# A change to a kernel

A Trainium2 kernel in Tile for eight cores. Each change is traced through the code before it is run; then its result is given, and at the end why.

## The inputs

From the reference program:

~~~python
kernel_name = 'mk_hybrid_d1_jaxref_r8_6378d1'
~~~

The reference program's inputs, by name, type and shape, before any split over the cores:

~~~text
L0_attn_a_x: bfloat16 [2, 1024, 512]
L0_attn_a_bv_q: bfloat16 [4, 128]
L0_attn_a_bv_k: bfloat16 [4, 128]
L0_attn_a_bv_v: bfloat16 [4, 128]
L0_attn_b_Wqkv: bfloat16 [512, 544]
L0_attn_b_Wo: bfloat16 [512, 512]
L0_ffn_weight: bfloat16 [512, 512]
L0_ffn_bias: bfloat16 [512]
L0_ffn_gate_w: bfloat16 [8, 512]
L0_ffn_in_channel_scale: bfloat16 [8, 512]
L0_ffn_out_channel_scale: bfloat16 [8, 512]
~~~

## The kernel

This version passes the check below. Parts that the changes do not touch are left out, as marked.

~~~python
import numpy as np
import ml_dtypes
import concourse.bass as bass
from concourse import mybir
BF = mybir.dt.bfloat16
F32 = mybir.dt.float32
I32 = mybir.dt.int32
AF = mybir.ActivationFunctionType
OP = mybir.AluOpType
AX = mybir.AxisListType
EPS = 1e-5
NEG = -1e30
QLIM2 = 225.0
KLIM2 = 16.0
GROUPS = [list(range(8))]
def input_shard_spec():
    return {"L0_attn_a_x": ("core_a", None, None)}
def _tables():
    bf = ml_dtypes.bfloat16
    own = np.zeros((8, 128, 800), np.float32)
    for pid in range(8):
        j = pid % 4
# ... lines 23 to 38 left out
    rr = np.zeros((128, 4, 32))
# ... lines 40 to 47 left out
    sm = np.zeros((128, 8, 128))
# ... lines 49 to 75 left out
def kernel(tc, ins, outs):
# ... lines 77 to 90 left out
    ) as pgen:
        pidg = nc.gpsimd.partition_id()
        own = sb.tile([128, 800], BF, name="own")
        nc.gpsimd.dma_start(out=own[:], in_=own_d[bass.ds(pidg, 1)].squeeze(0))
        pidv = nc.vector.partition_id()
        b4v = nc.vector.snap((pidv // 4) * 4)
        jv = nc.vector.snap(pidv % 4)
        pida = nc.scalar.partition_id()
        b4a = nc.scalar.snap((pida // 4) * 4)
        x = sb.tile([128, 8, 512], BF, name="x")
        com = sb.tile([128, 4356], BF, name="com")
        xr = x_in[0].rearrange("(n p) d -> p n d", p=128)
        nc.sync.dma_start(out=x[:, 0:1], in_=xr[:, 0:1])
        nc.scalar.dma_start(out=x[:, 1:2], in_=xr[:, 1:2])
        nc.sync.dma_start(out=x[:, 2:4], in_=xr[:, 2:4])
        nc.scalar.dma_start(out=com[:, 0:260], in_=com_d[:, 0:260])
        idf = sb.tile([128, 130], F32, name="idf")
        bvr = sb.tile([4, 3, 128], BF, name="bvr")
        for i, k in enumerate("qkv"):
            nc.sync.dma_start(out=bvr[:, i], in_=ins["L0_attn_a_bv_" + k][:, :])
        nc.scalar.dma_start(out=idf[:], in_=idf_d[:, :])
        gwr = sb.tile([8, 512], BF, name="gwr")
        nc.sync.dma_start(out=gwr[:], in_=ins["L0_ffn_gate_w"][:, :])
        nc.sync.dma_start(out=x[:, 4:6], in_=xr[:, 4:6])
        nc.sync.dma_start(out=x[:, 6:8], in_=xr[:, 6:8])
        wraw = sb.tile([128, 4, 512], BF, name="wraw")
        nc.sync.dma_start(out=wraw[:], in_=ins["L0_ffn_weight"][:, :].rearrange("(n p) d -> p n d", p=128))
        wqr = sb.tile([128, 4, 544], BF, name="wqr")
        nc.sync.dma_start(out=wqr[:], in_=ins["L0_attn_b_Wqkv"][:, :].rearrange("(n p) d -> p n d", p=128))
        bir = sb.tile([4, 128], BF, name="bir")
        nc.sync.dma_start(out=bir[:], in_=ins["L0_ffn_bias"][:].rearrange("(b p) -> b p", b=4))
        ics = sb.tile([8, 512], BF, name="ics")
        nc.sync.dma_start(out=ics[:], in_=ins["L0_ffn_in_channel_scale"][:, :])
        ocs = sb.tile([8, 512], BF, name="ocs")
        nc.sync.dma_start(out=ocs[:], in_=ins["L0_ffn_out_channel_scale"][:, :])
        nc.sync.dma_start(out=com[:, 260:4356], in_=com_d[:, 260:4356])
        wo = sb.tile([128, 4, 512], BF, name="wo")
        nc.sync.dma_start(out=wo[:], in_=ins["L0_attn_b_Wo"][:, :].rearrange("(n p) c -> p n c", p=128))
        bib = sb.tile([128, 512], BF, name="bib")
        nc.sync.dma_start(out=bib[:], in_=ins["L0_ffn_bias"][:].partition_broadcast(128))
        ident = com[:, 0:128]
        RM = com[:, 128:256].rearrange("p (a b) -> p a b", a=4)
        gsel = com[:, 256:260]
        KC = com[:, 260:1284].rearrange("p (k c) -> p k c", k=8)
        QC = com[:, 1284:3332].rearrange("p (f m q) -> p f m q", f=2, m=8)
        SELM = com[0:32, 3332:4356].rearrange("p (m c) -> p m c", m=8)
        SEL = own[:, 0:32]
        LB = own[:, 32:160]
        LA = own[:, 160:288]
        MASKN = own[:, 288:800]
        nhalf = sb.tile([128, 8], F32, name="nhalf")
        nc.gpsimd.memset(nhalf[:], -0.5)
        onesb = sb.tile([128, 128], BF, name="onesb")
        nc.vector.memset(onesb[:], 1.0)
        ones512 = sb.tile([128, 128], BF, name="ones512")
        nc.vector.memset(ones512[:], 1.0 / 512.0)
        onesf = sb.tile([128, 1], F32, name="onesf")
        nc.vector.memset(onesf[:], 1.0)
        wqp = sb.tile([128, 4, 32, 32], BF, name="wqp")
        wkv = sb.tile([128, 4, 4, 32], BF, name="wkv")
        kvc = sb.tile([128, 4, 32], BF, name="kvc")
        rmask = idf[:, 128:129]
        kmask = idf[:, 129:130]
        VA = sb.tile([128, 8, 32], BF, name="VA")
        nc.gpsimd.memset(VA[:], 1.0)
        wz = sb.tile([128, 512], BF, name="wz")
        nc.vector.memset(wz[:], 0.0)
        scratch = pav.tile([128, 512], F32, name="scratch", tag="av")
        def warm(n, src):
            for _ in range(n):
                nc.tensor.matmul(scratch[:], lhsT=wz[:, 0:128], rhs=src, start=True, stop=True)
        def gen(shape, dt=F32, name="g"):
            return pgen.tile(shape, dt, name=name, tag="gen")
        xn = sb.tile([128, 8, 512], BF, name="xn")
        kT = sb.tile([128, 4, 8, 128], BF, name="kT")
        qT = sb.tile([128, 4, 2, 128], BF, name="qT")
        xqT = sb.tile([128, 4, 2, 128], BF, name="xqT")
        ab = sb.tile([4, 3], F32, name="ab")
        bsg = sb.tile([4, 3, 128], F32, name="bsg")
        cT = sb.tile([128, 3, 4], F32, name="cT")
        tiny = sb.tile([4, 1], F32, name="tiny")
        nc.vector.memset(tiny[:], 1.2e-38)
        al4 = sb.tile([4, 3, 4], F32, name="al4")
        def binds():
            nc.scalar.activation(bsg[:], bvr[:], AF.Sign, bias=tiny[:])
            junk = sb.tile([4, 128], F32, name="junk")
            for i in range(3):
# ... lines 178 to 188 left out
        SC = 4.0 * 128 ** (-0.5) / 2.0
        def ln0(hf):
            st = []
            for t2 in range(0, 4, 2):
                bs = wk.tile([128, 2, 6], F32, name="bs")
                mv = wk.tile([128, 2, 2], F32, name="mv")
                for t in range(2):
                    nc.vector.bn_stats(bs[:, t], x[:, 4 * hf + t2 + t])
                for t in range(2):
                    nc.vector.bn_aggr(mv[:, t], bs[:, t])
                ve = wk.tile([128, 2], F32, name="ve0")
                nc.vector.tensor_scalar(ve[:], mv[:, :, 1], EPS, None, op0=OP.add)
                r = wk.tile([128, 2], F32, name="r0")
                nc.gpsimd.tensor_tensor(r[:], ve[:], nhalf[:, 0:2], op=OP.pow)
                st.append((mv, r))
                yield
            for t2 in range(0, 4, 2):
                mv, r = st[t2 // 2]
                kb = 4 * hf + t2
                nm = wk.tile([128, 2], F32, name="nm0")
                nc.vector.scalar_tensor_tensor(nm[:], mv[:, :, 0], -1.0, r[:], op0=OP.mult, op1=OP.mult)
                for t in range(2):
                    if hf == 0:
                        nc.vector.tensor_scalar(xn[:, kb + t], x[:, kb + t], r[:, t : t + 1], nm[:, t : t + 1], op0=OP.mult, op1=OP.add)
                    else:
                        nc.scalar.activation(xn[:, kb + t], x[:, kb + t], AF.Identity, scale=r[:, t : t + 1], bias=nm[:, t : t + 1])
                yield
                pk = psc.tile([128, 2, 4, 128], BF, name="pk", tag="sc")
                for t in range(2):
                    for h in range(4):
                        nc.tensor.transpose(pk[:, t, h], xn[:, kb + t, 128 * h : 128 * h + 128], ident)
                if hf == 0:
                    warm(2, xn[:, kb + 1])
                yield
                kv2 = kT[:, :, kb : kb + 2].rearrange("p h t c -> p t h c")
                if (t2 == 0) == (hf == 0):
                    nc.scalar.copy(kv2, pk[:])
                else:
                    nc.vector.tensor_copy(kv2, pk[:])
                yield
        def attnA(hf, res):
# ... lines 230 to 235 left out
            acc = pav.tile([128, 4, 128], F32, name="acc", tag="av")
            nkb = 4 * hf + 4
            first = [True]
            prev = None
            def sums(info, P):
                for z in range(2):
                    kb, q0, n = info[z]
                    for h in range(4):
                        vh = xn[:, kb, 128 * h : 128 * h + 128]
                        nc.tensor.matmul(acc[:, h, q0:128], lhsT=vh, rhs=onesb[:, 0:n], start=first[0], stop=False, skip_group_check=True)
                        first[0] = False
                        nc.tensor.matmul(acc[:, h, q0:128], lhsT=vh, rhs=P[:, z, h * n : h * n + n], start=False, stop=(kb == nkb - 1), skip_group_check=True)
            yield
            for kb2 in range(0, nkb, 2):
                ps = psc.tile([128, 2, 512], F32, name="psA", tag="sc")
                P = pp.tile([128, 2, 512], BF, name="PA", tag="P")
# ... lines 252 to 265 left out
                else:
                    for z in range(2):
                        w = 4 * info[z][2]
                        nc.scalar.activation(P[:, z, 0:w], ps[:, z, 0:w], AF.Tanh, scale=SC)
                if prev is not None:
                    sums(*prev)
                prev = (info, P)
                if kb2 == 0:
                    pr = gen([128, 4, 4, 32])
                    for t in range(4):
                        for h in range(4):
                            nc.tensor.matmul(pr[:, h, t], lhsT=x[:, 4 * hf + t, 128 * h : 128 * h + 128], rhs=SEL, start=(t == 0 and h == 0), stop=True, skip_group_check=True)
                    nc.scalar.copy(xqT[:, :, hf], pr[:].rearrange("p h t i -> p h (t i)"))
                yield
            sums(*prev)
            x1 = wk.tile([128, 4, 128], BF, name="x1")
            for h in range(4):
                nc.vector.scalar_tensor_tensor(x1[:, h], acc[:, h], cT[:, 2, h : h + 1], xqT[:, h, hf], op0=OP.mult, op1=OP.add)
            res.append(x1)
            yield
        wbT = sb.tile([128, 4, 512], BF, name="wbT")
        gw1 = sb.tile([128, 4, 8], BF, name="gw1")
        biT = sb.tile([128, 4], F32, name="biT")
        wm = sb.tile([128, 544], BF, name="wm")
        def prep_gate():
            gs = sb.tile([8, 1], F32, name="gs")
            gwc = sb.tile([8, 512], BF, name="gwc")
            nc.scalar.activation(gwc[:], gwr[:], AF.Copy, scale=-1.0 / 512.0, accum_out=gs[:])
            nc.scalar.activation(gwc[:], gwr[:], AF.Identity, bias=gs[:])
            yield
            pg = gen([128, 5, 8], BF)
            for b in range(4):
                nc.tensor.transpose(pg[:, b], gwc[:, 128 * b : 128 * b + 128], ident[0:8, 0:8])
            nc.tensor.transpose(pg[:, 4, 0:4], bir[:], ident[0:4, 0:4])
            nc.vector.tensor_copy(gw1[:], pg[:, 0:4])
            nc.vector.tensor_copy(biT[:], pg[:, 4, 0:4])
            yield
        def prep_w():
            for hb in range(4):
                pw = gen([128, 4, 128], BF)
                for ob in range(4):
                    nc.tensor.transpose(pw[:, ob], wraw[:, ob, 128 * hb : 128 * hb + 128], ident)
                nc.scalar.activation(wbT[:, hb], pw[:].rearrange("p a b -> p (a b)"), AF.Sign)
                if hb % 2 == 1:
                    yield
        def win(t, c0):
            return bass.AP(t.tensor, t.offset + c0, [list(t.ap[0]), [16, 16], [1, 32]])
        def prep_qkv():
            pm = gen([128, 512])
            pm2 = gen([128, 32])
# ... lines 316 to 324 left out
            yield
        def prep_win(eng, mh, b):
            eng.tensor_tensor(wqp[:, b, 16 * mh : 16 * mh + 16], win(wqr[:, b], 256 * mh), win(wm[:], 256 * mh), op=OP.subtract)
        def stats(xT, cols, n, wn):
            st = gen([128, 18], name="st")
            for b in range(4):
                nc.tensor.matmul(st[:, 0:1], lhsT=xT[:, b], rhs=ones512[:, 0:1], start=(b == 0), stop=(b == 3))
            for b in range(4):
                nc.tensor.matmul(st[:, 2 : 2 + n], lhsT=xT[:, b], rhs=cols(b), start=(b == 0), stop=(b == 3))
            sq = wk.tile([128, 4, 128], BF, name="sq")
            nc.vector.tensor_tensor(sq[:], xT[:], xT[:], op=OP.mult)
            for b in range(4):
                nc.tensor.matmul(st[:, 1:2], lhsT=sq[:, b], rhs=ones512[:, 0:1], start=(b == 0), stop=(b == 3))
            warm(wn, sq[:].rearrange("p a b -> p (a b)"))
            ss = wk.tile([128, 18], F32, name="ss")
            nc.vector.tensor_copy(ss[:, 0 : 2 + n], st[:, 0 : 2 + n])
            nv = wk.tile([128, 2], F32, name="nv")
            nc.vector.scalar_tensor_tensor(nv[:, 0:1], ss[:, 0:1], ss[:, 0:1], ss[:, 1:2], op0=OP.mult, op1=OP.subtract)
            nc.vector.tensor_scalar(nv[:, 1:2], nv[:, 0:1], -1.0, EPS, op0=OP.mult, op1=OP.add)
            r = wk.tile([128, 1], F32, name="r")
            nc.gpsimd.tensor_tensor(r[:], nv[:, 1:2], nhalf[:, 0:1], op=OP.pow)
            return ss, r
        def ffn(xT, natural, res, wn=0):
            pm = gen([128, 128], name="pm")
            for b in range(4):
                nc.tensor.matmul(pm[:], lhsT=ones512[:], rhs=xT[:, b], start=(b == 0), stop=(b == 3))
            pms = wk.tile([128, 128], F32, name="pms")
            nc.scalar.copy(pms[:], pm[:])
            ss, r = stats(xT, lambda b: gw1[:, b], 8, wn)
            yield
            mx = wk.tile([128, 1], F32, name="mx")
            nc.vector.reduce_max(mx[:], ss[:, 2:10], axis=AX.X)
            sd = wk.tile([128, 8], F32, name="sd")
            nc.vector.tensor_scalar(sd[:], ss[:, 2:10], mx[:], None, op0=OP.subtract)
            e = wk.tile([128, 8], F32, name="e")
            sm = wk.tile([128, 2], F32, name="sm")
            nc.scalar.activation(e[:], sd[:], AF.Exp, scale=r[:], accum_out=sm[:, 0:1])
            xc = wk.tile([128, 4, 128], BF, name="xc")
            nc.vector.tensor_tensor(xc[:], xT[:], pms[:].unsqueeze(1).to_broadcast([128, 4, 128]), op=OP.subtract)
            if natural:
# ... lines 365 to 367 left out
                xpb = wk.tile([128, 512], BF, name="xpb")
# ... lines 369 to 371 left out
            rt = wk.tile([128, 2, 8], BF, name="rt")
# ... lines 373 to 377 left out
            rT = wk.tile([8, 2, 128], BF, name="rT")
            nc.vector.tensor_copy(rT[:], prt[:])
            yield
            if not natural:
                xpb = wk.tile([128, 4, 128], BF, name="xpbT")
# ... lines 383 to 387 left out
            hT = wk.tile([128, 4, 128], BF, name="hT")
# ... lines 389 to 395 left out
            osc = wk.tile([128, 4, 128], F32, name="osc")
# ... lines 397 to 402 left out
            else:
                for ob in range(4):
                    for b in range(4):
                        nc.tensor.matmul(pmn[:, ob], lhsT=wbT[:, b, 128 * ob : 128 * ob + 128], rhs=hT[:, b], start=(b == 0), stop=(b == 3))
            t = wk.tile([128, 4, 128], BF, name="t")
            nc.vector.tensor_tensor(t[:], pmn[:], osc[:], op=OP.mult)
            x2 = wk.tile([128, 4, 128], BF, name="x2n" if natural else "x2")
            nc.vector.tensor_tensor(
                x2[:].rearrange("p a b -> p (a b)"),
                t[:].rearrange("p a b -> p (a b)"),
                xpb[:] if natural else xpb[:].rearrange("p a b -> p (a b)"),
                op=OP.add,
            )
            res.append(x2)
            yield
        QT = sb.tile([128, 2, 8, 128], BF, name="QT")
        KV = [sb.tile([128, 130], BF, name=f"KV{i}") for i in range(2)]
        EV = [sb.tile([128, 8, 130], BF, name=f"EV{i}") for i in range(2)]
        KU = sb.tile([128, 8, 128], BF, name="KU")
        VT = sb.tile([32, 8, 128], BF, name="VT")
        vv = sb.tile([128, 2, 2], F32, name="vv")
        flag = [sb.tile([1, 1], I32, name=f"flag{i}") for i in range(2)]
        kmax = [None, None]
        def qkv(hf, xT, wn=0):
            pkv = gen([128, 128], name="pkv")
            for b in range(4):
                nc.tensor.matmul(pkv[:], lhsT=wkv[:, b].rearrange("p g c -> p (g c)"), rhs=xT[:, b], start=(b == 0), stop=(b == 3))
            pks = wk.tile([128, 128], F32, name="pks")
            nc.scalar.copy(pks[:], pkv[:])
            ss, r = stats(xT, lambda b: kvc[:, b, 0:16], 16, wn)
            yield
            kn = wk.tile([128, 16], F32, name="kn")
            nc.vector.tensor_scalar(kn[:], ss[:, 2:18], r[:], 0.25, op0=OP.mult, op1=OP.mult)
            k2 = wk.tile([128, 16], F32, name="k2")
            nc.vector.tensor_tensor(k2[:], kn[:], kn[:], op=OP.mult)
            ks = wk.tile([128, 1], F32, name="ks")
            nc.vector.reduce_sum(ks[:], k2[:], axis=AX.X)
            nc.vector.tensor_copy(KV[hf][:, 128:130], ks[:].to_broadcast([128, 2]))
            prb = gen([128, 128], name="prb")
            nc.tensor.matmul(prb[:], lhsT=r[:].to_broadcast([128, 128]), rhs=idf[:, 0:128], start=True, stop=True)
            rb = wk.tile([128, 2, 128], F32, name="rb")
            nc.scalar.copy(rb[:, 0], prb[:])
            nc.scalar.activation(rb[:, 1], prb[:], AF.Copy, scale=rmask)
            nc.vector.tensor_tensor(KV[hf][:, 0:128], pks[:], rb[:, 0], op=OP.mult)
            with tc.collective(replica_groups=GROUPS, shared_outs=[EV[hf][:]], sems=1) as cc:
                (recv,) = cc.sems
                inc = cc.remote_dma_broadcast_einops(EV[hf][:], KV[hf][:], remote_sem=recv, repeat="R p f -> S p R f")
                cc.wait_inc(recv, inc, acquire=[EV[hf][:]])
            yield
            for mh in range(2):
                pq = gen([128, 4, 128], name="pq")
                for m in range(4):
                    for b in range(4):
                        h = 16 * mh + 4 * m
                        w = wqp[:, b, h : h + 4].rearrange("p g c -> p (g c)")
                        nc.tensor.matmul(pq[:, m], lhsT=w, rhs=xT[:, b], start=(b == 0), stop=(b == 3))
                ms = slice(4 * mh, 4 * mh + 4)
                nc.vector.tensor_tensor(QT[:, hf, ms], pq[:], rb[:, 1].unsqueeze(1).to_broadcast([128, 4, 128]), op=OP.mult)
                nc.vector.tensor_tensor(QT[:, hf, ms], QT[:, hf, ms], QC[:, hf, ms], op=OP.add)
                yield
            q2 = wk.tile([128, 8, 128], BF, name="q2")
            if hf == 0:
                nc.scalar.activation(q2[:], QT[:, hf], AF.Square)
            else:
                nc.gpsimd.tensor_tensor(q2[:], QT[:, hf], QT[:, hf], op=OP.mult)
            yield
            src = EV[hf][:, bass.ds(b4v, 4), 0:128].rearrange("p j (k i) -> p k j i", k=4)
            ks4 = slice(4 * hf, 4 * hf + 4)
            for k in range(4):
                nc.vector.scalar_tensor_tensor(
                    KU[:, 4 * hf + k].rearrange("p (j i) -> p j i", j=4), src[:, k], kmask, KC[:, 4 * hf + k].rearrange("p (j i) -> p j i", j=4),
                    op0=OP.mult, op1=OP.add,
                )
            km = wk.tile([128, 1], F32, name="km")
            nc.vector.reduce_max(km[:], EV[hf][:, :, 128:129], axis=AX.XY)
            if hf == 1:
                nc.vector.tensor_tensor(km[:], km[:], kmax[0][:], op=OP.max)
            kmax[hf] = km
            nc.vector.tensor_scalar(vv[:, hf, 1:2], km[:], KLIM2, None, op0=OP.is_gt)
            srcv = EV[hf][0:32, bass.ds(b4a, 4), 0:128].rearrange("p j (k i) -> p k j i", k=4)
            nc.scalar.copy(VT[:, ks4].rearrange("p k (j i) -> p k j i", j=4), srcv)
            yield
            pn = gen([128, 8, 4], name="pn")
            for m in range(8):
                nc.tensor.matmul(pn[:, m], lhsT=q2[:, m], rhs=gsel, start=(m == 0), stop=True, skip_group_check=True)
            qm = wk.tile([128, 1], F32, name="qm")
            nc.vector.reduce_max(qm[:], pn[:].rearrange("p a b -> p (a b)"), axis=AX.X)
            nc.vector.tensor_scalar(vv[:, hf, 0:1], qm[:], QLIM2, None, op0=OP.is_gt)
            pf = gen([1, 2], name="pf")
            nc.tensor.matmul(pf[:], lhsT=onesf[:], rhs=vv[:, hf], start=True, stop=True)
            fs = wk.tile([1, 1], F32, name="fs")
            nc.vector.reduce_sum(fs[:], pf[:], axis=AX.X)
            nc.vector.tensor_copy(flag[hf][:], fs[:])
            pv = gen([128, 4, 32], BF, name="pv")
            for k in range(4):
                nc.tensor.transpose(pv[:, k], VT[:, 4 * hf + k], ident[0:32, 0:32])
            nc.vector.tensor_copy(VA[:, ks4, 0:16], pv[:, :, 16:32])
            yield
        def guard(hf):
            fv = nc.values_load(flag[hf][0:1, 0:1], engines=[mybir.EngineType.PE, mybir.EngineType.DVE], min_val=0, max_val=256)
            with tc.If(fv > 0):
                mx = wk.tile([128, 32, 2], F32, name="mxn")
                for c in range(hf + 1):
                    for h in range(32):
                        m, g = h // 4, h % 4
                        rows = slice(32 * g, 32 * g + 32)
                        pt = psc.tile([128, 2, 512], F32, name="pt", tag="sc")
                        nc.tensor.matmul(
                            pt[:, 0], lhsT=QT[rows, hf, m], rhs=KU[rows, 4 * c : 4 * c + 4].rearrange("p k q -> p (k q)"), start=True, stop=True
                        )
                        if c == hf:
                            sm = wk.tile([128, 512], F32, name="smn")
                            nc.vector.tensor_tensor(sm[:], pt[:, 0], MASKN, op=OP.add)
                            nc.vector.reduce_max(mx[:, h, c : c + 1], sm[:], axis=AX.X)
                        else:
                            nc.vector.reduce_max(mx[:, h, c : c + 1], pt[:, 0], axis=AX.X)
                if hf == 1:
                    nc.vector.tensor_tensor(mx[:, :, 0], mx[:, :, 0], mx[:, :, 1], op=OP.max)
                nm = wk.tile([128, 32], BF, name="nmn")
                nc.vector.tensor_scalar(nm[:], mx[:, :, 0], -1.0, None, op0=OP.mult)
                ptn = gen([32, 128], BF, name="ptn")
                nc.tensor.transpose(ptn[:], nm[:], ident)
                nmT = wk.tile([32, 128], BF, name="nmT")
                nc.vector.tensor_copy(nmT[:], ptn[:])
                for mh in range(2):
                    pmx = gen([128, 4, 128], name="pmx")
                    for m in range(4):
                        nc.tensor.matmul(pmx[:, m], lhsT=SELM[:, 4 * mh + m], rhs=nmT[:], start=True, stop=True)
                    ms = slice(4 * mh, 4 * mh + 4)
                    nc.vector.tensor_tensor(QT[:, hf, ms], QT[:, hf, ms], pmx[:], op=OP.add)
        def attnB(hf, res):
            av = [pav.tile([128, 4, 128], F32, name=f"av{u}", tag="av") for u in range(2)]
            last_kb = 4 * hf + 3
            items = []
            for kb in range(4 * hf + 4):
                q0 = max(0, 32 * (kb - 4 * hf))
                items += [(kb, q0, m0, m1) for m0, m1 in ([(0, 4), (4, 8)] if q0 < 64 else [(0, 8)])]
            def scores(it):
                kb, q0, m0, m1 = it
                n = 128 - q0
                w = (m1 - m0) * n
                diag = kb >= 4 * hf
                Ps = []
                for gp in range(2):
                    ps = psc.tile([128, 2, 512], F32, name="psB", tag="sc")
                    for z in range(2):
                        rows = slice(64 * gp + 32 * z, 64 * gp + 32 * z + 32)
                        nc.tensor.matmul(
                            ps[:, z, 0:w].rearrange("p (m q) -> p m q", q=n), lhsT=KU[rows, kb], rhs=QT[rows, hf, m0:m1, q0:128], start=True, stop=not diag, skip_group_check=True
                        )
                    if diag:
                        for z in range(2):
                            rows = slice(64 * gp + 32 * z, 64 * gp + 32 * z + 32)
                            for ma in range(m0, m1, 4):
                                pv = ps[:, z, 0:w].rearrange("p (m q) -> p m q", q=n)[:, ma - m0 : ma - m0 + 4, 0:32]
                                nc.tensor.matmul(pv, lhsT=LB[rows], rhs=RM[rows], start=False, stop=True, skip_group_check=True)
                    P = pp.tile([128, 2, 512], BF, name="PB", tag="P")
                    nc.scalar.activation(P[:, :, 0:w], ps[:, :, 0:w], AF.Exp)
                    Ps.append(P)
                return Ps
            def values(it, Ps):
                kb, q0, m0, m1 = it
                n = 128 - q0
                for ma in range(m0, m1, 4):
                    for g in range(4):
                        nc.tensor.matmul(
                            av[ma // 4][32 * g : 32 * g + 32, :, q0:128],
                            lhsT=VA[:, kb],
                            rhs=Ps[g // 2][:, g % 2, (ma - m0) * n : (ma - m0 + 4) * n].rearrange("p (m q) -> p m q", q=n),
                            start=(kb == 0),
                            stop=(kb == last_kb),
                            skip_group_check=True,
                        )
            prev = None
            for it in items:
                Ps = scores(it)
                if prev is not None:
                    values(*prev)
                prev = (it, Ps)
                yield
            values(*prev)
            res.append(av)
            yield
        def post(av, x2, res):
            pT = gen([128, 8, 4, 32], BF, name="pT")
            for mh in range(2):
                ar = wk.tile([128, 4, 128], BF, name=f"ar{mh}")
                if mh == 0:
                    nc.vector.tensor_copy(ar[:], av[mh][:])
                else:
                    nc.scalar.copy(ar[:], av[mh][:])
                for m in range(4):
                    nc.tensor.transpose(pT[:, 4 * mh + m].rearrange("p a b -> p (a b)"), ar[:, m], ident)
            rec = wk.tile([128, 8, 4], F32, name="rec")
            nc.vector.reciprocal(rec[:], pT[:, :, :, 16])
            at = wk.tile([128, 8, 4, 16], BF, name="at")
            nc.vector.tensor_tensor(at[:], pT[:, :, :, 0:16], rec[:].unsqueeze(3).to_broadcast([128, 8, 4, 16]), op=OP.mult)
            pa = gen([128, 4, 128], BF, name="pa")
            for b in range(4):
                nc.tensor.transpose(pa[:, b], at[:, 2 * b : 2 * b + 2].rearrange("p a b c -> p (a b c)"), ident)
            aT = wk.tile([128, 4, 128], BF, name="aT")
            nc.vector.tensor_copy(aT[:], pa[:])
            yield
            px = gen([128, 4, 128], name="pxo")
            for ob in range(4):
                for b in range(4):
                    nc.tensor.matmul(px[:, ob], lhsT=wo[:, b, 128 * ob : 128 * ob + 128], rhs=aT[:, b], start=(b == 0), stop=(b == 3))
            x3 = wk.tile([128, 4, 128], BF, name="x3")
            nc.vector.tensor_tensor(x3[:], x2[:], px[:], op=OP.add)
            res.append(x3)
            yield
        EO = [sb.tile([128, 8, 512], BF, name=f"EO{i}") for i in range(2)]
        def ship(hf, xo):
            with tc.collective(replica_groups=GROUPS, shared_outs=[EO[hf][:]], sems=1) as cc:
                (recv,) = cc.sems
                inc = cc.remote_dma_broadcast_einops(EO[hf][:], xo[:].rearrange("p a b -> p (a b)"), remote_sem=recv, repeat="R p f -> S p R f")
                cc.wait_inc(recv, inc, acquire=[EO[hf][:]])
            o = outs[0][:, :, :].rearrange("b (h i j) d -> h i b (j d)", h=2, j=4)
            for b in range(2):
                (nc.sync if b == 0 else nc.scalar).dma_start(
                    out=o[hf, :, b], in_=EO[hf][:, 4 * b : 4 * b + 4].rearrange("p j d -> p (j d)")
                )
        def main():
            def go(g, n=1000):
                for _ in range(n):
                    if next(g, 0) == 0:
                        return
            R = {k: [] for k in ("x1a", "x1b", "x2a", "x2b", "ava", "avb", "x3a", "x3b", "x4a", "x4b")}
            warm(16, wz[:])
            l0, l1, bi, pg = ln0(0), ln0(1), binds(), prep_gate()
            pw, pq = prep_w(), prep_qkv()
            go(l0, 2)
            go(bi, 1)
            go(pg, 1)
            go(l0)
            go(bi)
            a0 = attnA(0, R["x1a"])
            go(a0, 1)
            go(pw)
            warm(3, kT[:, 0, 0:4].rearrange("p a b -> p (a b)"))
            go(a0, 1)
            go(l1, 1)
            go(a0, 1)
            go(l1, 1)
            go(a0)
            go(pg)
            f0 = ffn(R["x1a"][0], False, R["x2a"], 3)
            go(f0, 1)
            go(l1, 1)
            go(pq, 1)
            go(f0, 1)
            go(l1, 1)
            go(f0, 1)
            go(l1, 2)
            go(pq)
            go(f0, 1)
            go(l1, 1)
            for b in range(4):
                prep_win(nc.gpsimd, 0, b)
            go(f0)
            go(l1)
            for b in range(4):
                prep_win(nc.vector, 1, b)
            q0 = qkv(0, R["x2a"][0], 4)
            a1 = attnA(1, R["x1b"])
            go(q0, 1)
            go(a1, 1)
            go(q0, 3)
            go(a1, 1)
            go(q0, 1)
            go(a1, 1)
            go(q0, 1)
            go(a1, 1)
            go(q0)
            go(a1)
            guard(0)
            b0 = attnB(0, R["ava"])
            f1 = ffn(R["x1b"][0], False, R["x2b"])
            for _ in range(5):
                go(f1, 1)
                go(b0, 1)
            q1 = qkv(1, R["x2b"][0])
            for _ in range(8):
                go(q1, 1)
                go(b0, 1)
            go(b0)
            go(q1)
            p0 = post(R["ava"][0], R["x2a"][0], R["x3a"])
            go(p0, 1)
            guard(1)
            b1 = attnB(1, R["avb"])
            go(b1, 1)
            go(p0, 1)
            go(b1, 1)
            go(p0)
            go(b1, 1)
            f2 = ffn(R["x3a"][0], True, R["x4a"])
            for _ in range(5):
                go(f2, 1)
                go(b1, 1)
            ship(0, R["x4a"][0])
            go(b1)
            go(post(R["avb"][0], R["x2b"][0], R["x3b"]))
            go(ffn(R["x3b"][0], True, R["x4b"]))
            ship(1, R["x4b"][0])
        E = mybir.EngineType
        with tc.manual_schedule(engines={E.PE, E.DVE, E.Activation, E.Pool}):
            main()
~~~

## The check

Each version is built for the chip and then run in the instruction-level simulator with its race detector on. The run must end, and the outputs must be finite and agree with the reference within bounds. A version can fail by a data race, a semaphore race, a deadlock, NaN or inf, wrong values, a read of memory that it has not written, or a refusal by the build. The simulator fills memory that was never written with NaN and refuses most reads of bytes that still belong to an earlier tile. Tile gives a tile its slot at its first write; tiles of one tag take their slots in the order in which the code first writes them, while other ready work may be reordered; a deadlock over slots is found when the kernel is built.

## Change 1, to the kernel above

~~~diff
--- before.py
+++ after.py
@@ -107,7 +107,7 @@
         idf = sb.tile([128, 130], F32, name="idf")
         bvr = sb.tile([4, 3, 128], BF, name="bvr")
         for i, k in enumerate("qkv"):
-            nc.sync.dma_start(out=bvr[:, i], in_=ins["L0_attn_a_bv_" + k][:, :])
+            nc.scalar.dma_start(out=bvr[:, i], in_=ins["L0_attn_a_bv_" + k][:, :])
         nc.scalar.dma_start(out=idf[:], in_=idf_d[:, :])
         gwr = sb.tile([8, 512], BF, name="gwr")
         nc.sync.dma_start(out=gwr[:], in_=ins["L0_ffn_gate_w"][:, :])
@@ -278,10 +278,9 @@
                     nc.scalar.copy(xqT[:, :, hf], pr[:].rearrange("p h t i -> p h (t i)"))
                 yield
             sums(*prev)
-            x1 = wk.tile([128, 4, 128], BF, name="x1")
+            x1 = res
             for h in range(4):
-                nc.vector.scalar_tensor_tensor(x1[:, h], acc[:, h], cT[:, 2, h : h + 1], xqT[:, h, hf], op0=OP.mult, op1=OP.add)
-            res.append(x1)
+                nc.vector.scalar_tensor_tensor(x1[:, h, hf], acc[:, h], cT[:, 2, h : h + 1], xqT[:, h, hf], op0=OP.mult, op1=OP.add)
             yield
         wbT = sb.tile([128, 4, 512], BF, name="wbT")
         gw1 = sb.tile([128, 4, 8], BF, name="gw1")
@@ -343,6 +342,85 @@
             nc.vector.tensor_scalar(nv[:, 1:2], nv[:, 0:1], -1.0, EPS, op0=OP.mult, op1=OP.add)
             r = wk.tile([128, 1], F32, name="r")
             nc.gpsimd.tensor_tensor(r[:], nv[:, 1:2], nhalf[:, 0:1], op=OP.pow)
+            return ss, r
+        def ffn1(x1, x2, wn):
+            f2 = lambda t: t.rearrange("p b f q -> p b (f q)")
+            pm = gen([128, 256], name="pm2")
+            for b in range(4):
+                nc.tensor.matmul(pm[:], lhsT=ones512[:], rhs=f2(x1[:])[:, b], start=(b == 0), stop=(b == 3))
+            pms = wk.tile([128, 256], BF, name="pms2")
+            nc.scalar.copy(pms[:], pm[:])
+            ss, r = stats2(x1, lambda b: gw1[:, b], 8, wn)
+            yield
+            mx = wk.tile([128, 2], F32, name="mx2")
+            nc.vector.reduce_max(mx[:], ss[:, :, 2:10], axis=AX.X)
+            sd = wk.tile([128, 2, 8], F32, name="sd2")
+            nc.vector.tensor_tensor(sd[:], ss[:, :, 2:10], mx[:].unsqueeze(2).to_broadcast([128, 2, 8]), op=OP.subtract)
+            e = wk.tile([128, 2, 8], F32, name="e2")
+            sm = wk.tile([128, 2], F32, name="sm2")
+            for f in range(2):
+                nc.scalar.activation(e[:, f], sd[:, f], AF.Exp, scale=r[:, f : f + 1], accum_out=sm[:, f : f + 1])
+            xc = wk.tile([128, 4, 256], BF, name="xc2")
+            nc.vector.tensor_tensor(xc[:], f2(x1[:]), pms[:].unsqueeze(1).to_broadcast([128, 4, 256]), op=OP.subtract)
+            yield
+            rc = wk.tile([128, 2], F32, name="rc2")
+            nc.vector.reciprocal(rc[:], sm[:])
+            rr = wk.tile([128, 2], F32, name="rr2")
+            nc.vector.tensor_tensor(rr[:], rc[:], r[:], op=OP.mult)
+            rt = wk.tile([128, 2, 2, 8], BF, name="rt2")
+            nc.vector.tensor_tensor(rt[:, 0], e[:], rc[:].unsqueeze(2).to_broadcast([128, 2, 8]), op=OP.mult)
+            nc.vector.tensor_tensor(rt[:, 1], e[:], rr[:].unsqueeze(2).to_broadcast([128, 2, 8]), op=OP.mult)
+            prt = gen([8, 2, 2, 128], BF, name="prt2")
+            for z in range(2):
+                for f in range(2):
+                    nc.tensor.transpose(prt[:, z, f], rt[:, z, f], ident)
+            rT = wk.tile([8, 2, 256], BF, name="rT2")
+            nc.vector.tensor_copy(rT[:], prt[:].rearrange("p z f q -> p z (f q)"))
+            yield
+            xpb = wk.tile([128, 4, 256], BF, name="xpb2")
+            for b in range(4):
+                nc.gpsimd.tensor_scalar(xpb[:, b], f2(x1[:])[:, b], 1.0, biT[:, b : b + 1], op0=OP.mult, op1=OP.add)
+            pi = psc.tile([128, 4, 256], F32, name="pi2", tag="sc")
+            for b in range(4):
+                nc.tensor.matmul(pi[:, b], lhsT=ics[:, 128 * b : 128 * b + 128], rhs=rT[:, 0], start=True, stop=True)
+            hT = wk.tile([128, 4, 256], BF, name="hT2")
+            for b in range(0, 4, 2):
+                nc.vector.tensor_tensor(hT[:, b : b + 2], xc[:, b : b + 2], pi[:, b : b + 2], op=OP.mult)
+            po = psc.tile([128, 4, 256], F32, name="po2", tag="sc")
+            for b in range(4):
+                nc.tensor.matmul(po[:, b], lhsT=ocs[:, 128 * b : 128 * b + 128], rhs=rT[:, 1], start=True, stop=True)
+            osc = wk.tile([128, 4, 256], F32, name="osc2")
+            nc.scalar.copy(osc[:], po[:])
+            yield
+            for o2 in range(0, 4, 2):
+                pmn = gen([128, 2, 256], name="pmn2")
+                for b in range(4):
+                    for ob in range(2):
+                        nc.tensor.matmul(pmn[:, ob], lhsT=wbT[:, b, 128 * (o2 + ob) : 128 * (o2 + ob) + 128], rhs=hT[:, b], start=(b == 0 and ob == 0), stop=(b == 3), skip_group_check=True)
+                t = wk.tile([128, 2, 256], BF, name="t2")
+                nc.vector.tensor_tensor(t[:], pmn[:], osc[:, o2 : o2 + 2], op=OP.mult)
+                nc.vector.tensor_tensor(f2(x2[:])[:, o2 : o2 + 2], t[:], xpb[:, o2 : o2 + 2], op=OP.add)
+                yield
+        def stats2(xT, cols, n, wn):
+            st = gen([128, 2, 18], name="st2")
+            for f in range(2):
+                for b in range(4):
+                    nc.tensor.matmul(st[:, f, 0:1], lhsT=xT[:, b, f], rhs=ones512[:, 0:1], start=(b == 0 and f == 0), stop=(b == 3), skip_group_check=True)
+                for b in range(4):
+                    nc.tensor.matmul(st[:, f, 2 : 2 + n], lhsT=xT[:, b, f], rhs=cols(b), start=False, stop=(b == 3), skip_group_check=True)
+            sq = wk.tile([128, 4, 2, 128], BF, name="sq2")
+            for f in range(2):
+                nc.vector.tensor_tensor(sq[:, :, f], xT[:, :, f], xT[:, :, f], op=OP.mult)
+                for b in range(4):
+                    nc.tensor.matmul(st[:, f, 1:2], lhsT=sq[:, b, f], rhs=ones512[:, 0:1], start=False, stop=(b == 3), skip_group_check=True)
+            warm(wn, sq[:, 0:2].rearrange("p a b c -> p (a b c)"))
+            ss = wk.tile([128, 2, 18], F32, name="ss2")
+            nc.vector.tensor_copy(ss[:, :, 0 : 2 + n], st[:, :, 0 : 2 + n])
+            nv = wk.tile([128, 2, 2], F32, name="nv2")
+            nc.vector.tensor_tensor(nv[:, 0], ss[:, :, 0], ss[:, :, 0], op=OP.mult)
+            nc.vector.scalar_tensor_tensor(nv[:, 1], ss[:, :, 1], EPS, nv[:, 0], op0=OP.add, op1=OP.subtract)
+            r = wk.tile([128, 2], F32, name="r2")
+            nc.gpsimd.tensor_tensor(r[:], nv[:, 1], nhalf[:, 0:2], op=OP.pow)
             return ss, r
         def ffn(xT, natural, res, wn=0):
             pm = gen([128, 128], name="pm")
@@ -416,87 +494,93 @@
             res.append(x2)
             yield
         QT = sb.tile([128, 2, 8, 128], BF, name="QT")
-        KV = [sb.tile([128, 130], BF, name=f"KV{i}") for i in range(2)]
-        EV = [sb.tile([128, 8, 130], BF, name=f"EV{i}") for i in range(2)]
+        KV = sb.tile([128, 258], BF, name="KV")
+        EV = sb.tile([128, 8, 258], BF, name="EV")
         KU = sb.tile([128, 8, 128], BF, name="KU")
         VT = sb.tile([32, 8, 128], BF, name="VT")
-        vv = sb.tile([128, 2, 2], F32, name="vv")
+        vv = sb.tile([128, 3], F32, name="vv")
         flag = [sb.tile([1, 1], I32, name=f"flag{i}") for i in range(2)]
-        kmax = [None, None]
-        def qkv(hf, xT, wn=0):
-            pkv = gen([128, 128], name="pkv")
-            for b in range(4):
-                nc.tensor.matmul(pkv[:], lhsT=wkv[:, b].rearrange("p g c -> p (g c)"), rhs=xT[:, b], start=(b == 0), stop=(b == 3))
-            pks = wk.tile([128, 128], F32, name="pks")
+        def qkv(x2, wn):
+            f2 = lambda t: t.rearrange("p b f q -> p b (f q)")
+            pkv = gen([128, 256], name="pkv")
+            for b in range(4):
+                nc.tensor.matmul(pkv[:], lhsT=wkv[:, b].rearrange("p g c -> p (g c)"), rhs=f2(x2[:])[:, b], start=(b == 0), stop=(b == 3))
+            pks = wk.tile([128, 256], F32, name="pks")
             nc.scalar.copy(pks[:], pkv[:])
-            ss, r = stats(xT, lambda b: kvc[:, b, 0:16], 16, wn)
-            yield
-            kn = wk.tile([128, 16], F32, name="kn")
-            nc.vector.tensor_scalar(kn[:], ss[:, 2:18], r[:], 0.25, op0=OP.mult, op1=OP.mult)
-            k2 = wk.tile([128, 16], F32, name="k2")
-            nc.vector.tensor_tensor(k2[:], kn[:], kn[:], op=OP.mult)
-            ks = wk.tile([128, 1], F32, name="ks")
-            nc.vector.reduce_sum(ks[:], k2[:], axis=AX.X)
-            nc.vector.tensor_copy(KV[hf][:, 128:130], ks[:].to_broadcast([128, 2]))
-            prb = gen([128, 128], name="prb")
-            nc.tensor.matmul(prb[:], lhsT=r[:].to_broadcast([128, 128]), rhs=idf[:, 0:128], start=True, stop=True)
-            rb = wk.tile([128, 2, 128], F32, name="rb")
+            ss, r = stats2(x2, lambda b: kvc[:, b, 0:16], 16, wn)
+            yield
+            pqs = []
+            for hf in range(2):
+                pq = psc.tile([128, 8, 128], F32, name="pq", tag="sc")
+                for m in range(8):
+                    for b in range(4):
+                        w = wqp[:, b, 4 * m : 4 * m + 4].rearrange("p g c -> p (g c)")
+                        nc.tensor.matmul(pq[:, m], lhsT=w, rhs=x2[:, b, hf], start=(b == 0), stop=(b == 3))
+                pqs.append(pq)
+                if hf == 0:
+                    prb = gen([128, 2, 128], name="prb")
+                    for f in range(2):
+                        nc.tensor.matmul(prb[:, f], lhsT=r[:, f : f + 1].to_broadcast([128, 128]), rhs=idf[:, 0:128], start=True, stop=True)
+            rb = wk.tile([128, 2, 2, 128], F32, name="rb")
             nc.scalar.copy(rb[:, 0], prb[:])
             nc.scalar.activation(rb[:, 1], prb[:], AF.Copy, scale=rmask)
-            nc.vector.tensor_tensor(KV[hf][:, 0:128], pks[:], rb[:, 0], op=OP.mult)
-            with tc.collective(replica_groups=GROUPS, shared_outs=[EV[hf][:]], sems=1) as cc:
+            kn = wk.tile([128, 2, 16], F32, name="kn")
+            nc.vector.scalar_tensor_tensor(kn[:], ss[:, :, 2:18], 0.25, r[:].unsqueeze(2).to_broadcast([128, 2, 16]), op0=OP.mult, op1=OP.mult)
+            k2 = wk.tile([128, 2, 16], F32, name="k2")
+            nc.vector.tensor_tensor(k2[:], kn[:], kn[:], op=OP.mult)
+            ks = wk.tile([128, 2], F32, name="ks")
+            nc.vector.reduce_sum(ks[:], k2[:], axis=AX.X)
+            nc.vector.tensor_copy(KV[:, 256:258], ks[:])
+            nc.vector.tensor_tensor(KV[:, 0:256], pks[:], rb[:, 0].rearrange("p f q -> p (f q)"), op=OP.mult)
+            with tc.collective(replica_groups=GROUPS, shared_outs=[EV[:]], sems=1) as cc:
                 (recv,) = cc.sems
-                inc = cc.remote_dma_broadcast_einops(EV[hf][:], KV[hf][:], remote_sem=recv, repeat="R p f -> S p R f")
-                cc.wait_inc(recv, inc, acquire=[EV[hf][:]])
-            yield
-            for mh in range(2):
-                pq = gen([128, 4, 128], name="pq")
-                for m in range(4):
-                    for b in range(4):
-                        h = 16 * mh + 4 * m
-                        w = wqp[:, b, h : h + 4].rearrange("p g c -> p (g c)")
-                        nc.tensor.matmul(pq[:, m], lhsT=w, rhs=xT[:, b], start=(b == 0), stop=(b == 3))
-                ms = slice(4 * mh, 4 * mh + 4)
-                nc.vector.tensor_tensor(QT[:, hf, ms], pq[:], rb[:, 1].unsqueeze(1).to_broadcast([128, 4, 128]), op=OP.mult)
-                nc.vector.tensor_tensor(QT[:, hf, ms], QT[:, hf, ms], QC[:, hf, ms], op=OP.add)
-                yield
-            q2 = wk.tile([128, 8, 128], BF, name="q2")
-            if hf == 0:
-                nc.scalar.activation(q2[:], QT[:, hf], AF.Square)
-            else:
-                nc.gpsimd.tensor_tensor(q2[:], QT[:, hf], QT[:, hf], op=OP.mult)
-            yield
-            src = EV[hf][:, bass.ds(b4v, 4), 0:128].rearrange("p j (k i) -> p k j i", k=4)
-            ks4 = slice(4 * hf, 4 * hf + 4)
-            for k in range(4):
+                inc = cc.remote_dma_broadcast_einops(EV[:], KV[:], remote_sem=recv, repeat="R p f -> S p R f")
+                cc.wait_inc(recv, inc, acquire=[EV[:]])
+            yield
+            def qt(hf):
+                q2 = wk.tile([128, 8, 128], BF, name="q2")
+                for mh in range(2):
+                    ms = slice(4 * mh, 4 * mh + 4)
+                    nc.vector.tensor_tensor(QT[:, hf, ms], pqs[hf][:, ms], rb[:, 1, hf].unsqueeze(1).to_broadcast([128, 4, 128]), op=OP.mult)
+                    nc.vector.tensor_tensor(QT[:, hf, ms], QT[:, hf, ms], QC[:, hf, ms], op=OP.add)
+                    if hf == 0:
+                        nc.scalar.activation(q2[:, ms], QT[:, hf, ms], AF.Square)
+                    else:
+                        nc.gpsimd.tensor_tensor(q2[:, ms], QT[:, hf, ms], QT[:, hf, ms], op=OP.mult)
+                return q2
+            def judge(hf, q2):
+                pn = gen([128, 8, 4], name="pn")
+                for m in range(8):
+                    nc.tensor.matmul(pn[:, m], lhsT=q2[:, m], rhs=gsel, start=(m == 0), stop=True, skip_group_check=True)
+                qm = wk.tile([128, 1], F32, name="qm")
+                nc.vector.reduce_max(qm[:], pn[:].rearrange("p a b -> p (a b)"), axis=AX.X)
+                nc.vector.tensor_scalar(vv[:, hf : hf + 1], qm[:], QLIM2, vv[:, 2:3], op0=OP.is_gt, op1=OP.add)
+                pf = gen([1, 1], name="pf")
+                nc.tensor.matmul(pf[:], lhsT=onesf[:], rhs=vv[:, hf : hf + 1], start=True, stop=True)
+                nc.vector.tensor_copy(flag[hf][:], pf[:])
+            qa = qt(0)
+            yield
+            src = EV[:, bass.ds(b4v, 4), 0:256].rearrange("p j (k i) -> p k j i", k=8)
+            for k in range(8):
                 nc.vector.scalar_tensor_tensor(
-                    KU[:, 4 * hf + k].rearrange("p (j i) -> p j i", j=4), src[:, k], kmask, KC[:, 4 * hf + k].rearrange("p (j i) -> p j i", j=4),
-                    op0=OP.mult, op1=OP.add,
+                    KU[:, k].rearrange("p (j i) -> p j i", j=4), src[:, k], kmask, KC[:, k].rearrange("p (j i) -> p j i", j=4), op0=OP.mult, op1=OP.add
                 )
-            km = wk.tile([128, 1], F32, name="km")
-            nc.vector.reduce_max(km[:], EV[hf][:, :, 128:129], axis=AX.XY)
-            if hf == 1:
-                nc.vector.tensor_tensor(km[:], km[:], kmax[0][:], op=OP.max)
-            kmax[hf] = km
-            nc.vector.tensor_scalar(vv[:, hf, 1:2], km[:], KLIM2, None, op0=OP.is_gt)
-            srcv = EV[hf][0:32, bass.ds(b4a, 4), 0:128].rearrange("p j (k i) -> p k j i", k=4)
-            nc.scalar.copy(VT[:, ks4].rearrange("p k (j i) -> p k j i", j=4), srcv)
-            yield
-            pn = gen([128, 8, 4], name="pn")
-            for m in range(8):
-                nc.tensor.matmul(pn[:, m], lhsT=q2[:, m], rhs=gsel, start=(m == 0), stop=True, skip_group_check=True)
-            qm = wk.tile([128, 1], F32, name="qm")
-            nc.vector.reduce_max(qm[:], pn[:].rearrange("p a b -> p (a b)"), axis=AX.X)
-            nc.vector.tensor_scalar(vv[:, hf, 0:1], qm[:], QLIM2, None, op0=OP.is_gt)
-            pf = gen([1, 2], name="pf")
-            nc.tensor.matmul(pf[:], lhsT=onesf[:], rhs=vv[:, hf], start=True, stop=True)
-            fs = wk.tile([1, 1], F32, name="fs")
-            nc.vector.reduce_sum(fs[:], pf[:], axis=AX.X)
-            nc.vector.tensor_copy(flag[hf][:], fs[:])
-            pv = gen([128, 4, 32], BF, name="pv")
-            for k in range(4):
-                nc.tensor.transpose(pv[:, k], VT[:, 4 * hf + k], ident[0:32, 0:32])
-            nc.vector.tensor_copy(VA[:, ks4, 0:16], pv[:, :, 16:32])
+                if k == 3:
+                    km = wk.tile([128, 1], F32, name="km")
+                    nc.vector.reduce_max(km[:], EV[:, :, 256:258], axis=AX.XY)
+                    nc.vector.tensor_scalar(vv[:, 2:3], km[:], KLIM2, None, op0=OP.is_gt)
+                    judge(0, qa)
+            srcv = EV[0:32, bass.ds(b4a, 4), 0:256].rearrange("p j (k i) -> p k j i", k=8)
+            for z in range(2):
+                nc.scalar.copy(VT[:, 4 * z : 4 * z + 4].rearrange("p k (j i) -> p k j i", j=4), srcv[:, 4 * z : 4 * z + 4])
+            yield
+            qb = qt(1)
+            pv = gen([128, 8, 32], BF, name="pv")
+            for k in range(8):
+                nc.tensor.transpose(pv[:, k], VT[:, k], ident[0:32, 0:32])
+            nc.vector.tensor_copy(VA[:, :, 0:16], pv[:, :, 16:32])
+            yield
+            judge(1, qb)
             yield
         def guard(hf):
             fv = nc.values_load(flag[hf][0:1, 0:1], engines=[mybir.EngineType.PE, mybir.EngineType.DVE], min_val=0, max_val=256)
@@ -608,7 +692,7 @@
                 for b in range(4):
                     nc.tensor.matmul(px[:, ob], lhsT=wo[:, b, 128 * ob : 128 * ob + 128], rhs=aT[:, b], start=(b == 0), stop=(b == 3))
             x3 = wk.tile([128, 4, 128], BF, name="x3")
-            nc.vector.tensor_tensor(x3[:], x2[:], px[:], op=OP.add)
+            nc.vector.tensor_tensor(x3[:], x2, px[:], op=OP.add)
             res.append(x3)
             yield
         EO = [sb.tile([128, 8, 512], BF, name=f"EO{i}") for i in range(2)]
@@ -627,68 +711,50 @@
                 for _ in range(n):
                     if next(g, 0) == 0:
                         return
-            R = {k: [] for k in ("x1a", "x1b", "x2a", "x2b", "ava", "avb", "x3a", "x3b", "x4a", "x4b")}
+            R = {k: [] for k in ("ava", "avb", "x3a", "x3b", "x4a", "x4b")}
+            x1 = sb.tile([128, 4, 2, 128], BF, name="x1")
+            x2 = sb.tile([128, 4, 2, 128], BF, name="x2")
             warm(16, wz[:])
             l0, l1, bi, pg = ln0(0), ln0(1), binds(), prep_gate()
             pw, pq = prep_w(), prep_qkv()
             go(l0, 2)
             go(bi, 1)
+            go(l0)
             go(pg, 1)
-            go(l0)
             go(bi)
-            a0 = attnA(0, R["x1a"])
+            a0 = attnA(0, x1)
             go(a0, 1)
-            go(pw)
             warm(3, kT[:, 0, 0:4].rearrange("p a b -> p (a b)"))
             go(a0, 1)
+            go(l1, 2)
+            go(a0, 1)
+            go(pg)
+            go(l1, 2)
+            go(a0)
+            go(pw, 1)
             go(l1, 1)
-            go(a0, 1)
             go(l1, 1)
-            go(a0)
-            go(pg)
-            f0 = ffn(R["x1a"][0], False, R["x2a"], 3)
-            go(f0, 1)
-            go(l1, 1)
-            go(pq, 1)
-            go(f0, 1)
-            go(l1, 1)
-            go(f0, 1)
-            go(l1, 2)
+            go(pw)
+            go(l1)
+            a1 = attnA(1, x1)
+            go(a1, 2)
             go(pq)
-            go(f0, 1)
-            go(l1, 1)
+            go(a1)
             for b in range(4):
                 prep_win(nc.gpsimd, 0, b)
-            go(f0)
-            go(l1)
             for b in range(4):
                 prep_win(nc.vector, 1, b)
-            q0 = qkv(0, R["x2a"][0], 4)
-            a1 = attnA(1, R["x1b"])
-            go(q0, 1)
-            go(a1, 1)
-            go(q0, 3)
-            go(a1, 1)
-            go(q0, 1)
-            go(a1, 1)
-            go(q0, 1)
-            go(a1, 1)
-            go(q0)
-            go(a1)
+            go(ffn1(x1, x2, 4))
+            q = qkv(x2, 4)
+            go(q, 4)
             guard(0)
             b0 = attnB(0, R["ava"])
-            f1 = ffn(R["x1b"][0], False, R["x2b"])
-            for _ in range(5):
-                go(f1, 1)
-                go(b0, 1)
-            q1 = qkv(1, R["x2b"][0])
-            for _ in range(8):
-                go(q1, 1)
-                go(b0, 1)
+            go(b0, 1)
+            go(q, 1)
+            go(b0, 1)
+            go(q, 1)
             go(b0)
-            go(q1)
-            p0 = post(R["ava"][0], R["x2a"][0], R["x3a"])
-            go(p0, 1)
+            p0 = post(R["ava"][0], x2[:, :, 0], R["x3a"])
             guard(1)
             b1 = attnB(1, R["avb"])
             go(b1, 1)
@@ -702,8 +768,8 @@
                 go(b1, 1)
             ship(0, R["x4a"][0])
             go(b1)
-            go(post(R["avb"][0], R["x2b"][0], R["x3b"]))
-            go(ffn(R["x3b"][0], True, R["x4b"]))
+            go(post(R["avb"][0], x2[:, :, 1], R["x3b"]))
+            go(ffn(R["x3b"][0], True, R["x4b"], 4))
             ship(1, R["x4b"][0])
         E = mybir.EngineType
         with tc.manual_schedule(engines={E.PE, E.DVE, E.Activation, E.Pool}):
~~~

### Trace

1. The diff, in order:
   - `bvr` loads move from the sync to the scalar queue.
   - `attnA` writes `x1[:, h, hf]` of one shared `x1` [128,4,2,128] instead of a `wk` tile.
   - New `ffn1` and `stats2` handle both halves. Tag `gen`: `pm2`, `st2`, `prt2`, `pmn2`. Tag `sc`: `pi2`, `po2`, each 4 KiB or two banks. `warm(wn, …)` writes `scratch` (tag `av`).
   - `KV`, `EV` and `qkv` are merged: one collective, one semaphore, `pqs` holding two `sc` tiles, `vv` [128,3], `judge`, `qt`.
   - `post` takes an AP for `x2`.
   - `main` is reordered, and the last FFN becomes `ffn(R["x3b"][0], True, R["x4b"], 4)`.

2. DMA move. `bvr[:, i]` has three disjoint destinations, read by `nc.scalar.activation(bsg[:], bvr[:], …)`. Tile tracks that read-after-write whichever queue issues the copy. Closed by the dependency on `bvr`.

3. `x1`. For h=0..3, hf=0 and hf=1 the writes are [128,128] slices. `go(a0)` and `go(a1)` both end before `go(ffn1(x1, x2, 4))`, so all eight slices are written under that name before `f2(x1[:])` reads them. The parts of `attnA` left out do not touch that store.

4. `stats2` accumulation bits. `st` is [128,2,18] F32, 144 bytes, one bank. Does a later group without start add to stale data? The only `start` is at f=0, b=0, and it clears the whole bank's bits (the Trainium skill, PSUM page). Columns 2.., column 1 and everything at f=1 then find clear bits: the first matmul overwrites and b=1..3 add. All 128 partitions are written. The same holds for `pmn2`: `start=(b == 0 and ob == 0)` clears the bank, ob=1, b=0 overwrites, and later trips add.

5. `ffn1` arithmetic and operands.
   - Variance: `nv[:,1] = (E[x²]+EPS) − mean²`, then a power of −0.5 on Pool from SBUF. Right.
   - `sm` is written by two `accum_out` columns before `reciprocal(rc, sm)`.
   - `prt` is 2·2·128 bf16 = 1 KiB. `rT[:, 0]` is [8,256] against `ics` [8,128], giving [128,256] F32 = 1 KiB, so two outputs per bank and none crosses a bank.
   - `xpb` on Pool reads only SBUF. `pms2` in bf16 loses a little of a mean, and the difference is rounded to bf16 anyway.
   - `x2` is filled for o2=0 and o2=2, both halves.

6. `qkv` layout. `KV[:, 0:256]` is (f q), so with i=32, index k = 4f + q//32. `src` splits 256 as k=8, i=32, matching `KU[:, k]` and `KC[:, k]`. `KV[:, 256:258]` holds the two norms, and `reduce_max` over `EV[:, :, 256:258]` covers both. `kn` is (0.25·ss)·r as before. The collective acquires all of `EV` before the reads.

7. `vv`. `judge(0, qa)` reads `vv[:, 2:3]`, written just above it at k==3. Each entry is at most 2, summed over 128 partitions to 256, within `max_val=256`.

8. Yields of `q`: after stats (1), collective (2), `qt(0)` (3), `VT` (4). `go(q, 4)` ends with flag[0], KU, VT and QT[0] written, so `guard(0)` and the first `scores` are fed. Is `VA` ready for `values`? The first `b0` trip has `prev=None`. `go(q, 1)` then writes `VA[:, :, 0:16]`, and only then does the second trip call `values`. Closed.

9. `sc` slots. `pqs[1]` is read only in `qt(1)`, which comes after `guard(0)` and the first `b0` trip. With two slots, `pqs[0]`'s slot is free after `qt(0)`. `pt` and the two `psB` tiles can reuse it in turn if slots come from a free pool, each being read before the next is needed. A strict rotation would stall here, but nothing printed shows a strict rotation.

10. `av` slots around `p0` and `b1`. `go(b1, 1)` now precedes `go(p0, 1)`. The first `b1` trip only scores; `values`, the first write of the new `av` tiles, runs in the second trip, after `post` copied both old ones. Order sound.

11. `scratch`. `scratch = pav.tile(…, tag="av")` is one tile, written by every `warm`. Its slot is released after its last accessor. In the passing code the last warm was in `q0 = qkv(0, …, 4)`; `f1`, `q1`, `f2` and the last `ffn` had wn=0, so `scratch` was gone before `attnB(0)` first wrote `av0`. Now the last `ffn` passes wn=4, so `stats` runs `warm(4, sq…)` at the very end. `scratch` therefore lives from `warm(16, wz[:])` to the end.

12. Who needs that slot meanwhile? `acc` of `attnA` takes one other slot at a time. `attnB(0)` needs two at once: `values` on (0,0,0,4) writes `av[0]`, and on (0,0,4,8) it writes `av[1]`; both live until `post`. With `scratch` that is three live tiles under tag `av`, one bank each.

13. How many slots does `pav` have? The pool lines (77 to 90) are left out, so count banks. PSUM has 8 per partition (the Trainium skill, PSUM page). `sc` tiles take two banks. One slot cannot do, since `pqs[1]` is held across `guard(0)`; three slots would leave two banks for `av` and `gen`, while `av` alone needs two. So `sc` has two slots, four banks, and `av` plus `gen` share at most four. Three for `av` would leave one for `gen`. `prep_qkv` opens `pm` and `pm2` together under `gen`, which suggests two there; the matmuls between are left out, so that is likely, not proved.

14. With `av` at two slots: `scratch` holds one and `av0` takes the other. `av1` waits for the release of `scratch`, which waits for the last warm. That warm reads `sq` of x3b, which comes from `post` of `avb`, which comes after `attnB(0)` finishes. The cycle is closed on every schedule and would be found when the kernel is built.

15. Weighing. SBUF growth cannot be totalled from the printed lines. Steps 2 to 10 leave no certain fault. The long-lived `scratch` against two live `av` tiles is the one fault, met at the build, and depends only on `pav` having two slots, which the bank count favours. Forecast: a slot deadlock.

Verdict before the run: it deadlocks (chance of passing: 24 in 100).

### Result

The version deadlocked.

~~~text
concourse.bass_interp.DeadlockException: Deadlock detected!
Tile pt_908 (needed by I-906, BassTileConditionalBlock from kernel.py::587) is waiting for a slot of tag 'sc' of pool 'psc' (bufs=2); only 1 of that tag's slots is held (by pq_811), but this control-flow block can't start until as many are free as its body uses.
If the tiles on a line above must be live at the same time, raise bufs= for their tag or give some of them another tag.
Core 0, ins I-1089, InstMatmult from kernel.py::634 deadlocked waiting for instruction I-1079, InstTensorTensor from kernel.py::616 to complete in instruction I-1089
Core 0, ins I-1089, InstMatmult from kernel.py::634 deadlocked waiting for instruction I-906, BassTileConditionalBlock from kernel.py::587 to start in instruction I-1089
Core 0, ins I-1089, InstMatmult from kernel.py::634 deadlocked waiting for instruction I-1064, InstMatmult from kernel.py::594 to start in instruction I-1089
Core 0, ins I-1090, InstMatmult from kernel.py::634 deadlocked waiting for instruction I-1079, InstTensorTensor from kernel.py::616 to complete in instruction I-1090
Core 0, ins I-1090, InstMatmult from kernel.py::634 deadlocked waiting for instruction I-1089, InstMatmult from kernel.py::634 to start in instruction I-1090
Core 0, ins I-1090, InstMatmult from kernel.py::634 deadlocked waiting for instruction I-1064, InstMatmult from kernel.py::594 to start in instruction I-1090
Core 0, ins I-1091, InstMatmult from kernel.py::642 deadlocked waiting for instruction I-1089, InstMatmult from kernel.py::634 to start in instruction I-1091
Core 0, ins I-1091, InstMatmult from kernel.py::642 deadlocked waiting for instruction I-1064, InstMatmult from kernel.py::594 to start in instruction I-1091
Core 0, ins I-1091, InstMatmult from kernel.py::642 deadlocked waiting for instruction I-1090, InstMatmult from kernel.py::634 to start in instruction I-1091
Core 0, ins I-1092, InstMatmult from kernel.py::642 deadlocked waiting for instruction I-1089, InstM
~~~

## Trying a fix

The message gives `psc` two slots of tag `sc`, one held by `pq_811`, and says the block from line 587 cannot start until as many are free as its body uses. Its body allocates `pt` in that tag. `qkv` fills both `pqs`. `qt(0)` frees the first, but the second is read only by `qt(1)`, after the fourth yield, while `guard(0)` comes before it. The read left behind the block is the fault. A repair must read `pqs[1]` before `guard(0)`; moving `qb = qt(1)` above that yield keeps both tiles and all merged work. The same slip sits in tag `av`: the last `ffn` now warms one lifelong `scratch` while `attnB` needs two tiles. Two `av` slots are likely (steps 11 to 14), so each `warm` gets its own tile. The message's end is cut.

~~~diff
--- before.py
+++ after.py
@@ -156,6 +156,8 @@
         wz = sb.tile([128, 512], BF, name="wz")
         nc.vector.memset(wz[:], 0.0)
-        scratch = pav.tile([128, 512], F32, name="scratch", tag="av")
         def warm(n, src):
+            if n == 0:
+                return
+            scratch = pav.tile([128, 512], F32, name="scratch", tag="av")
             for _ in range(n):
                 nc.tensor.matmul(scratch[:], lhsT=wz[:, 0:128], rhs=src, start=True, stop=True)
@@ -574,6 +576,6 @@
             for z in range(2):
                 nc.scalar.copy(VT[:, 4 * z : 4 * z + 4].rearrange("p k (j i) -> p k j i", j=4), srcv[:, 4 * z : 4 * z + 4])
-            yield
             qb = qt(1)
+            yield
             pv = gen([128, 8, 32], BF, name="pv")
             for k in range(8):
~~~

Both `pq` tiles are read before `guard(0)`, so its block finds two free `sc` slots; `guard(1)` follows all of `b0`'s scores. `qt(1)` writes only `QT[:, 1]` and a `q2` that `judge(1, qb)` reads later. A warm tile ends with its call, and no warm falls while two `av` tiles are unread. The remaining risk is a fault in the merged code that the block hid, such as a `gen` slot or a race. Chance of passing: 77 in 100.

The patched version passed the check.

The pass confirms that freeing `pqs[1]` before `guard(0)` cures the fault; the patched version was not run on a chip. `qt(1)` now stands ahead of the guard and the first `b0` trip. "A repair must read `pqs[1]` before `guard(0)`" is too strong: the second half could be computed late under another tag, as the message offers. "The same slip sits in tag `av`" is not shown either: the printed message names no `av` tile, the `scratch` hunk guesses at left-out pool lines, and no run tested it alone.

## Why change 1 failed

The rule comes from the message: a control-flow block starts only when as many slots of a tag are free as its body uses. At c=0 the body of `guard(0)` allocates one `pt` per head, 32 in all, so it uses both slots. The held tile's last reader stands behind the block on the ordered DVE queue, so each waits for the other. The original kept `pq` under `gen` and read it within its own stretch.

On a chip. The build stops while the instructions are being ordered, so no program exists and nothing reaches a chip.

The trace in hindsight. Wrong cause first: the trace decided on step 14, `scratch` against two `av` tiles, while the message names tag `sc`. Step 9 had the right lines and closed them: its premise was that `pt` and the `psB` tiles "can reuse it in turn if slots come from a free pool", but the block waits for both slots at its start. Step 15's "Steps 2 to 10 leave no certain fault" and "the one fault" are therefore false. Step 8's "`guard(0)` and the first `scores` are fed" holds for data only.

Step 13's two `sc` slots are confirmed by bufs=2. Its `av` count rested on the left-out pool lines and is still open. The patched version cannot have that second fault, if it was one: each `warm` call takes its own tile, and none falls while two `av` tiles await their readers.

To carry over. When a change holds a pool tile across a `tc.If` whose body allocates under the same tag, count the slots the whole body uses as needed at its start. Where the body does not use the held tile and its last reader's queue is an ordered one that the body uses, as here, either that many must be free beside the held tile, or the held tile's last reader must come before the block or its first write behind it, or one of the two must take another tag, as the message offers.
